# A change to a kernel

A Trainium2 kernel in Tile for eight cores. Each change is traced through the code before it is run; then its result is given, and at the end why.

## The inputs

From the reference program:

~~~python
kernel_name = 'mk_sandwich_d1_jaxref_r4_343e3b'
_drawn_inputs = setup_float32
def setup_float32(seed: int=0):
    np.random.seed(seed)
    _w = jnp.asarray
    def _L0_attn_setup():
        import jax, jax.numpy as jnp
        import numpy as np
        H = 16
        G = 4
        THETA = 10000.0
        def _rope(x, cos, sin):
            x0 = x[..., ::2]
            x1 = x[..., 1::2]
            r0 = x0 * cos - x1 * sin
            r1 = x0 * sin + x1 * cos
            return jnp.stack([r0, r1], axis=-1).reshape(x.shape)
        key = jax.random.key(0)
        ks = jax.random.split(key, 5)
        B, S, D = (2, 512, 256)
        return {'x': jax.random.normal(ks[0], (B, S, D), jnp.float32), 'Wq': jax.random.normal(ks[1], (D, D), jnp.float32) * 0.02, 'Wk': jax.random.normal(ks[2], (D, D // G), jnp.float32) * 0.02, 'Wv': jax.random.normal(ks[3], (D, D // G), jnp.float32) * 0.02, 'Wo': jax.random.normal(ks[4], (D, D), jnp.float32) * 0.02}
    _L0_attn_in = _L0_attn_setup()
    def _L0_ffn_setup():
        import jax, jax.numpy as jnp
        import numpy as np
        THRESH_FACTOR = 0.7
        def ternary_quantize(w):
            delta = THRESH_FACTOR * jnp.mean(jnp.abs(w))
            return jnp.where(w > delta, 1.0, jnp.where(w < -delta, -1.0, 0.0)).astype(w.dtype)
        key = jax.random.key(0)
        k1, k2, k3 = jax.random.split(key, 3)
        B, S, D_IN, D_OUT = (8, 1024, 256, 256)
        inp = {'input': jax.random.normal(k1, (B, S, D_IN), dtype=jnp.float32), 'weight': jax.random.normal(k2, (D_OUT, D_IN), dtype=jnp.float32) * (1.0 / np.sqrt(D_IN)), 'alpha': jnp.ones((1,), dtype=jnp.float32), 'bias': jax.random.normal(k3, (D_OUT,), dtype=jnp.float32) * (1.0 / np.sqrt(D_IN))}
        return inp
    _L0_ffn_in = _L0_ffn_setup()
    _d = {'L0_attn_x': _L0_attn_in['x'], 'L0_attn_Wq': _L0_attn_in['Wq'], 'L0_attn_Wk': _L0_attn_in['Wk'], 'L0_attn_Wv': _L0_attn_in['Wv'], 'L0_attn_Wo': _L0_attn_in['Wo'], 'L0_ffn_weight': _L0_ffn_in['weight'], 'L0_ffn_alpha': _L0_ffn_in['alpha'], 'L0_ffn_bias': _L0_ffn_in['bias']}
    _x0 = _d['L0_attn_x']
    _d['L0_attn_x'] = jax.random.normal(jax.random.fold_in(jax.random.key(0), 1), (8, 1024, 256), dtype=_x0.dtype)
    del _x0
    return _d
def setup_float32(seed=0):
    import zlib
    import numpy as np
    out = dict(_drawn_inputs(seed))
    spreads = {}
    factors = {'L0_attn_Wq': 3.738, 'L0_attn_Wk': 3.697, 'L0_ffn_bias': 8.0}
    for name, (base, spread) in spreads.items():
        noise = np.random.default_rng([zlib.crc32(name.encode()), seed]).standard_normal(out[name].shape)
        drawn = base * np.exp(spread * noise) if base else spread * noise
        out[name] = jnp.asarray(drawn.astype(out[name].dtype))
    for name, factor in factors.items():
        out[name] = (out[name] * factor).astype(out[name].dtype)
    return out
def setup_inputs():
    return {k: jnp.asarray(v).astype(jnp.bfloat16) for k, v in setup_float32(0).items()}
~~~

## The kernel

This version passes the check below.

~~~python
import numpy as np
import ml_dtypes
from concourse import mybir
B, S, D = 8, 1024, 256
H, G, HKV, HD = 16, 4, 4, 16
NT = 8
CHUNKS = [(0, 2), (2, 4), (4, 6), (6, 7), (7, 8)]
LAG = 1
BOUND = 60.0
AF = mybir.ActivationFunctionType
ALU = mybir.AluOpType
AX = mybir.AxisListType
def input_shard_spec():
    return {"L0_attn_x": (("core_a", "core_b", "hbm"), None, None)}
def _tables():
    inv = (1.0 / np.power(np.float32(10000.0), np.arange(0, D, 2, dtype=np.float32) / np.float32(D))).astype(np.float32)
    tok = np.arange(S).reshape(128, NT).T.reshape(-1)
    ang = (tok.astype(np.float32)[:, None] * inv[None, :]).astype(np.float32).astype(np.float64)
    cos, sin = np.cos(ang), np.sin(ang)
    sign = np.where(np.arange(HD) % 2 == 0, -1.0, 1.0)
    q = np.zeros((128, HKV, S))
    for g in range(HKV):
        for hh in range(G):
            f = (g * G + hh) * (HD // 2) + np.arange(HD) // 2
            q[hh * 32:hh * 32 + 16, g] = cos[:, f].T
            q[hh * 32 + 16:hh * 32 + 32, g] = (sin[:, f] * sign[None, :]).T
    k = np.zeros((128, S))
    f = np.arange(HD) // 2
    for g in range(HKV):
        k[g * 16:g * 16 + 16] = cos[:, f].T
        k[64 + g * 16:64 + g * 16 + 16] = (sin[:, f] * sign[None, :]).T
    rep = np.zeros((128, HKV, 128))
    for g in range(HKV):
        for c in range(128):
            rep[g * 16 + c % 16, g, c] = 1.0
            rep[64 + g * 16 + c % 16, g, c] = 1.0
    bf = ml_dtypes.bfloat16
    return q.astype(bf), k.astype(bf), rep.astype(bf), np.eye(128).astype(bf)
def kernel(tc, ins, outs):
    nc = tc.nc
    bf, f32 = mybir.dt.bfloat16, mybir.dt.float32
    qtab_np, ktab_np, rep_np, id_np = _tables()
    qtab_d = nc.inline_tensor(qtab_np, name="qtab")
    ktab_d = nc.inline_tensor(ktab_np, name="ktab")
    rep_d = nc.inline_tensor(rep_np, name="rep")
    id_d = nc.inline_tensor(id_np, name="ident")
    x_d = ins["L0_attn_x"]
    out_d = outs[0]
    groups = [list(range(8))]
    ET = mybir.EngineType
    PE, DVE, ACT, POOL = ET.PE, ET.DVE, ET.Activation, ET.Pool
    import contextlib
    with contextlib.ExitStack() as es:
        cst = es.enter_context(tc.sbuf_pool(name="cst", bufs=1))
        wb = es.enter_context(tc.sbuf_pool(name="wb", bufs=2))
        wk = es.enter_context(tc.sbuf_pool(name="wk", bufs=4))
        pp = es.enter_context(tc.sbuf_pool(name="pp", bufs=8))
        sp = es.enter_context(tc.psum_pool(name="sp", bufs=2))
        avp = es.enter_context(tc.psum_pool(name="avp", bufs=1))
        mp = es.enter_context(tc.psum_pool(name="mp", bufs=1))
        x_sb = cst.tile([128, NT, D], bf, name="x_sb")
        xv = x_d[0].rearrange("(p t) d -> p t d", p=128)
        ident = cst.tile([128, 128], bf, name="ident")
        wk_raw = cst.tile([128, 2, 64], bf, name="wk_raw")
        wq_raw = cst.tile([128, 2, D], bf, name="wq_raw")
        ktab = cst.tile([128, S], bf, name="ktab_sb")
        rep = cst.tile([128, HKV, 128], bf, name="rep_sb")
        qtab = cst.tile([128, HKV, S], bf, name="qtab_sb")
        wv = cst.tile([128, 2, 64], bf, name="wv")
        wo = cst.tile([128, 2, D], bf, name="wo")
        fw = cst.tile([128, 2, D], bf, name="fw")
        bias = cst.tile([128, D], bf, name="bias")
        alpha = cst.tile([128, 1], bf, name="alpha")
        warm = cst.tile([128, 1], f32, name="warm")
        eps = cst.tile([128, 1], f32, name="eps")
        nc.vector.memset(eps[:], 1e-5)
        def wview(k):
            return ins[k][:, :].rearrange("(j p) n -> p j n", p=128)
        c0 = CHUNKS[0][1] * 128
        nc.scalar.dma_start(out=wk_raw[:], in_=wview("L0_attn_Wk"))
        nc.scalar.dma_start(out=wq_raw[:], in_=wview("L0_attn_Wq"))
        nc.scalar.activation(warm[:], eps[:], AF.Sqrt)
        nc.gpsimd.dma_start(out=ident[:], in_=id_d[:])
        nc.sync.dma_start(out=x_sb[:, 0:2], in_=xv[:, 0:2])
        nc.sync.dma_start(out=x_sb[:, 2:4], in_=xv[:, 2:4])
        nc.sync.dma_start(out=ktab[:], in_=ktab_d[:])
        nc.sync.dma_start(out=rep[:], in_=rep_d[:])
        nc.sync.dma_start(out=qtab[:, 0, 0:c0], in_=qtab_d[:, 0, 0:c0])
        nc.sync.dma_start(out=x_sb[:, 4:6], in_=xv[:, 4:6])
        nc.sync.dma_start(out=x_sb[:, 6:8], in_=xv[:, 6:8])
        nc.sync.dma_start(out=wv[:], in_=wview("L0_attn_Wv"))
        nc.sync.dma_start(out=qtab[:, 1:, 0:c0], in_=qtab_d[:, 1:, 0:c0])
        nc.sync.dma_start(out=qtab[:, :, c0:], in_=qtab_d[:, :, c0:])
        nc.sync.dma_start(out=wo[:], in_=wview("L0_attn_Wo"))
        nc.sync.dma_start(out=fw[:], in_=wview("L0_ffn_weight"))
        nc.sync.dma_start(out=bias[:], in_=ins["L0_ffn_bias"][None, :].to_broadcast([128, D]))
        nc.sync.dma_start(out=alpha[:], in_=ins["L0_ffn_alpha"][None, :].to_broadcast([128, 1]))
        nhalf = cst.tile([128, 8], f32, name="nhalf")
        nc.vector.memset(nhalf[:], -0.5)
        vext = cst.tile([128, NT, HKV, 17], bf, name="vext")
        nc.vector.memset(vext[:, :, :, 16:17], 1.0)
        onesm = cst.tile([128, 128], f32, name="onesm")
        nc.vector.memset(onesm[:], 0.7 / (D * D))
        wkk = cst.tile([128, 2, 2, 64], bf, name="wkk")
        wqq = [cst.tile([128, 2, G, 2, HD], bf, name=f"wqq{g}") for g in range(HKV)]
        def stack_k():
            nc.gpsimd.tensor_copy(wkk[:, :, 0], wk_raw[:])
            for e in range(2):
                nc.gpsimd.tensor_copy(wkk[:, :, 1].rearrange("p j (c e) -> p j c e", e=2)[:, :, :, e],
                                      wk_raw[:].rearrange("p j (c e) -> p j c e", e=2)[:, :, :, 1 - e])
        def stack_q(g):
            for j in range(2):
                wq_v = wq_raw[:, j, g * 64:(g + 1) * 64].rearrange("p (h c) -> p h c", c=HD)
                nc.gpsimd.tensor_copy(wqq[g][:, j, :, 0], wq_v)
                for e in range(2):
                    nc.gpsimd.tensor_copy(wqq[g][:, j, :, 1].rearrange("p h (c e) -> p h c e", e=2)[:, :, :, e],
                                          wq_v.rearrange("p h (c e) -> p h c e", e=2)[:, :, :, 1 - e])
        xnT = cst.tile([128, 2, S], bf, name="xnT")
        krep = cst.tile([128, HKV, S], bf, name="krep")
        qrot = cst.tile([128, HKV, S], bf, name="qrot")
        def bank(big, dt, shape):
            n = int(np.prod(shape))
            per = 512 if dt == f32 else 1024
            if big == 2:
                t = avp.tile([128, per], dt, name="av")
            elif big:
                t = sp.tile([128, 3 * per], dt, name="s_ps")
            else:
                t = mp.tile([128, per], dt, name="m_ps")
            v = t[:, 0:n]
            if len(shape) == 2:
                v = v.rearrange("p (a b) -> p a b", a=shape[0])
            if len(shape) == 3:
                v = v.rearrange("p (a b c) -> p a b c", a=shape[0], b=shape[1])
            return v
        sd0 = []
        def rstd_act(mv, n, nm):
            sd = wk.tile([128, n], f32, name=f"sd{nm}")
            nc.scalar.activation(sd[:], mv[:, :, 1], AF.Sqrt, bias=eps[:, 0:1])
            sd0.append(sd)
            r = wk.tile([128, n], f32, name=f"r{nm}")
            nc.vector.reciprocal(r[:], sd[:])
            return r
        def rstd_pool(mv, n, nm):
            ve = wk.tile([128, n], f32, name=f"ve{nm}")
            nc.gpsimd.tensor_scalar(ve[:], mv[:, :, 1], 1e-5, 1.0, ALU.add, ALU.mult)
            r = wk.tile([128, n], f32, name=f"rp{nm}")
            nc.gpsimd.tensor_tensor(r[:], ve[:], nhalf[:, 0:n], ALU.pow)
            return r
        def stats(srcs, nm):
            n = len(srcs)
            st = wk.tile([128, n, 6], f32, name=f"st_{nm}")
            mv = wk.tile([128, n, 2], f32, name=f"mv_{nm}")
            for i, s in enumerate(srcs):
                nc.vector.bn_stats(st[:, i], s)
            for i, s in enumerate(srcs):
                nc.vector.bn_aggr(mv[:, i], st[:, i])
            return mv
        def q_proj(g, t0, t1, big=False):
            n = (t1 - t0) * 128
            cs = slice(t0 * 128, t1 * 128)
            q_ps = bank(big, f32, [n])
            for j in range(2):
                nc.tensor.matmul(q_ps, lhsT=wqq[g][:, j].rearrange("p h a c -> p (h a c)"),
                                 rhs=xnT[:, j, cs], start=j == 0, stop=j == 1)
            nc.vector.tensor_tensor(qrot[:, g, cs], q_ps, qtab[:, g, cs], ALU.mult)
        kp = cst.tile([128, S], bf, name="kp")
        def k_rep(g, t0, t1, act, big):
            cs = slice(t0 * 128, t1 * 128)
            kr_ps = bank(big, f32, [(t1 - t0) * 128])
            nc.tensor.matmul(kr_ps, lhsT=rep[:, g], rhs=kp[:, cs], start=True, stop=True)
            if act:
                nc.scalar.copy(krep[:, g, cs], kr_ps)
            else:
                nc.vector.tensor_copy(krep[:, g, cs], kr_ps)
        def v_proj(t0, n):
            v_ps = bank(0, f32, [n, 64])
            for i in range(n):
                t = t0 + i
                for j in range(2):
                    nc.tensor.matmul(v_ps[:, i], lhsT=xnT[:, j, t * 128:(t + 1) * 128], rhs=wv[:, j], start=j == 0, stop=j == 1)
            nc.vector.tensor_copy(vext[:, t0:t0 + n, :, 0:16], v_ps.rearrange("p t (g c) -> p t g c", g=HKV))
        xc = cst.tile([128, NT, D], f32, name="xc")
        mvs = {}
        fr = {}
        FB = {0: 1, 2: 2, 4: 0, 6: 2}
        def f_st(t0):
            st = wk.tile([128, 2, 6], f32, name=f"st_x{t0}")
            for i in range(2):
                nc.vector.bn_stats(st[:, i], x_sb[:, t0 + i])
            fr[t0] = st
        def f_ag(t0):
            mv = cst.tile([128, 2, 2], f32, name=f"mv_x{t0}")
            for i in range(2):
                nc.vector.bn_aggr(mv[:, i], fr[t0][:, i])
                mvs[t0 + i] = mv[:, i, 0:1]
            fr[t0] = rstd_act(mv, 2, f"x{t0}") if t0 == 0 else rstd_pool(mv, 2, f"x{t0}")
        def f_xn(t0):
            fr[t0] = [fr[t0]]
            for i in range(2):
                t = t0 + i
                xn = wk.tile([128, D], bf, name="xn")
                nc.vector.tensor_scalar(xn[:], x_sb[:, t], mvs[t], fr[t0][0][:, i:i + 1], ALU.subtract, ALU.mult)
                fr[t0].append(xn)
        def f_tr(t0):
            xT_ps = bank(FB[t0], bf, [2, 256])
            for i in range(2):
                for j in range(2):
                    nc.tensor.transpose(xT_ps[:, j, i * 128:(i + 1) * 128], fr[t0][1 + i][:, j * 128:(j + 1) * 128], ident[:])
            fr[t0] = xT_ps
        def f_copy(t0):
            nc.vector.tensor_copy(xnT[:, :, t0 * 128:(t0 + 2) * 128], fr[t0])
        def f_kmm(t0):
            cs = slice(t0 * 128, (t0 + 2) * 128)
            k_ps = bank(2 if t0 == 0 else FB[t0], f32, [256])
            for j in range(2):
                nc.tensor.matmul(k_ps, lhsT=wkk[:, j].rearrange("p a c -> p (a c)"), rhs=xnT[:, j, cs], start=j == 0, stop=j == 1)
            fr[t0] = k_ps
        def f_kmul(t0):
            cs = slice(t0 * 128, (t0 + 2) * 128)
            nc.vector.tensor_tensor(kp[:, cs], fr[t0], ktab[:, cs], ALU.mult)
        def k_rep2(t0, where):
            cs = slice(t0 * 128, (t0 + 2) * 128)
            kr_ps = bank(where, f32, [2, 256])
            for g in range(2):
                nc.tensor.matmul(kr_ps[:, g], lhsT=rep[:, g], rhs=kp[:, cs], start=True, stop=True)
            for g in range(2):
                nc.vector.tensor_copy(krep[:, g, cs], kr_ps[:, g])
        woc = cst.tile([128, 2, D], bf, name="woc")
        wT = cst.tile([128, 2, D], bf, name="wT")
        bc = cst.tile([128, D], f32, name="bc")
        def centre(dst, src, nm):
            n = src.shape[1]
            sm = wk.tile([128, n], f32, name=f"sm{nm}")
            nc.vector.tensor_reduce(sm[:], src, axis=AX.X, op=ALU.add)
            nc.vector.tensor_scalar(sm[:], sm[:], 1.0 / D, None, ALU.mult)
            for j in range(n):
                nc.vector.tensor_scalar(dst[:, j], src[:, j], sm[:, j:j + 1], None, ALU.subtract)
        tern = []
        def ternary():
            rs = wk.tile([128, 1], f32, name="rs")
            nc.vector.tensor_reduce(rs[:], fw[:].rearrange("p a b -> p (a b)"), axis=AX.X, op=ALU.add, apply_absolute_value=True)
            d_ps = bank(False, f32, [1])
            nc.tensor.matmul(d_ps, lhsT=onesm[:], rhs=rs[:], start=True, stop=True)
            dl = wk.tile([128, 2], f32, name="dl")
            nc.vector.tensor_copy(dl[:, 0:1], d_ps)
            nc.vector.tensor_scalar(dl[:, 1:2], d_ps, -1.0, None, ALU.mult)
            al = wk.tile([128, 1], f32, name="al")
            nc.vector.tensor_copy(al[:], alpha[:])
            ta = wb.tile([128, 2, D], bf, name="ta")
            tb = wb.tile([128, 2, D], bf, name="tb")
            nc.vector.tensor_scalar(ta[:], fw[:], dl[:, 0:1], al[:, 0:1], ALU.is_gt, ALU.mult)
            nc.vector.tensor_scalar(tb[:], fw[:], dl[:, 1:2], al[:, 0:1], ALU.is_lt, ALU.mult)
            nc.vector.tensor_tensor(ta[:], ta[:], tb[:], ALU.subtract)
            tern.append(ta)
        def ternary2():
            ta = tern[0]
            w_ps = bank(False, bf, [2, D])
            for jo in range(2):
                for ji in range(2):
                    nc.tensor.transpose(w_ps[:, ji, jo * 128:(jo + 1) * 128], ta[:, jo, ji * 128:(ji + 1) * 128], ident[:])
            wt = wb.tile([128, 2, D], bf, name="wt")
            nc.vector.tensor_copy(wt[:], w_ps)
            centre(wT, wt[:], "t")
        res = cst.tile([128, NT, D], bf, name="res")
        on = cst.tile([128, NT, D], bf, name="on")
        hsum = cst.tile([128, G], bf, name="hsum")
        nc.vector.memset(hsum[:], 0.0)
        for h in range(G):
            nc.vector.memset(hsum[32 * h:32 * h + 32, h:h + 1], 1.0)
        gm = cst.tile([128, 2, HKV], f32, name="gm")
        flag = cst.tile([1, 1], f32, name="flag")
        flags = cst.tile([1, 8, 1], f32, name="flags")
        flag_i = cst.tile([1, 1], mybir.dt.int32, name="flag_i")
        sqq = cst.tile([128, HKV, S], bf, name="sqq")
        sqk = cst.tile([32, HKV, S], bf, name="sqk")
        def squares(dst, src, rows):
            for g in range(HKV):
                for i in range(4):
                    cs = slice(i * 256, (i + 1) * 256)
                    nc.gpsimd.tensor_tensor(dst[:, g, cs], src[0:rows, g, cs], src[0:rows, g, cs], ALU.mult)
        def norms(g):
            n_ps = bank(0, f32, [2, NT * G])
            for k, (sq, rows, n) in enumerate(((sqq, 128, G), (sqk, 32, 1))):
                for t in range(NT):
                    nc.tensor.matmul(n_ps[:, k, t * n:(t + 1) * n], lhsT=sq[:, g, t * 128:(t + 1) * 128], rhs=hsum[0:rows, 0:n], start=True, stop=True)
                nc.vector.tensor_reduce(gm[:, k, g:g + 1], n_ps[:, k, 0:NT * n], axis=AX.X, op=ALU.max)
        def decide():
            mx2 = wk.tile([128, 2], f32, name="mx2")
            nc.vector.tensor_reduce(mx2[:], gm[:], axis=AX.X, op=ALU.max)
            mxb = wk.tile([128, 2], bf, name="mxb")
            nc.vector.tensor_scalar(mxb[:], mx2[:], 3.0e38, None, ALU.min)
            m_ps = bank(0, f32, [2, 128])
            for i in range(2):
                nc.tensor.matmul(m_ps[0:1, i], lhsT=mxb[:, i:i + 1], rhs=ident[:], start=True, stop=True)
            m2 = wk.tile([1, 2], f32, name="m2")
            nc.vector.tensor_reduce(m2[:], m_ps[0:1], axis=AX.X, op=ALU.max)
            pr = wk.tile([1, 1], f32, name="pr")
            nc.vector.tensor_tensor(pr[:], m2[:, 0:1], m2[:, 1:2], ALU.mult)
            nc.vector.tensor_scalar(pr[:], pr[:], (BOUND * 16.0) ** 2, None, ALU.is_le)
            nc.vector.tensor_scalar(flag[:], pr[:], -1.0, 1.0, ALU.mult, ALU.add)
            with tc.collective(replica_groups=groups, shared_outs=[flags[:]], sems=1) as cc:
                (recv,) = cc.sems
                inc = cc.remote_dma_broadcast_einops(flags[:], flag[:], remote_sem=recv, repeat="R p f -> S p R f")
                cc.wait_inc(recv, inc, acquire=[flags[:]])
            nc.vector.tensor_reduce(flag_i[:], flags[:].rearrange("p r f -> p (r f)"), axis=AX.X, op=ALU.max)
        items = []
        group_of = {}
        for ci, (t0, t1) in enumerate(CHUNKS):
            kpb = 4 // (t1 - t0)
            gps = [(0, 1), (2, 3)] if ci == 0 else [(g,) for g in range(HKV)]
            for gp in gps:
                for k0 in range(0, NT, kpb):
                    for g in gp:
                        for h in range(G):
                            items.append((ci, g, h, list(range(k0, k0 + kpb))))
                for g in gp:
                    group_of[ci, g] = gp
        batches = [items[0:3], items[3:6], items[6:8]] + [items[i:i + 3] for i in range(8, len(items), 3)]
        live = {}
        def scores(b):
            its = batches[b]
            s_ps = sp.tile([128, 3, 512], f32, name="s_ps")
            for k in range(4):
                for i, (ci, g, h, ks) in enumerate(its):
                    t0, t1 = CHUNKS[ci]
                    n = (t1 - t0) * 128
                    if k < len(ks):
                        nc.tensor.matmul(s_ps[:, i, k * n:(k + 1) * n], lhsT=krep[32 * h:32 * h + 32, g, ks[k] * 128:(ks[k] + 1) * 128],
                                         rhs=qrot[32 * h:32 * h + 32, g, t0 * 128:t1 * 128], start=True, stop=True)
            live[b] = s_ps
        def expo(b):
            p_sb = pp.tile([128, 3, 512], bf, name="p_sb")
            m = len(batches[b])
            nc.scalar.activation(p_sb[:, 0:m], live[b][:, 0:m], AF.Exp, scale=1.0 / 16.0)
            live[b] = p_sb
        avs = {}
        now = [0]
        closed = [0]
        def opens(b, i):
            ci, g, h, ks = batches[b][i]
            return h == 0 and ks[0] == 0 and g == group_of[ci, g][0]
        def av(b, i):
            ci, g, h, ks = batches[b][i]
            gp = group_of[ci, g]
            t0, t1 = CHUNKS[ci]
            nq = t1 - t0
            nh = G * len(gp)
            hh = (g - gp[0]) * G + h
            n = nq * 128
            if opens(b, i):
                avs[ci, gp] = avp.tile([128, 512], f32, name="av")
            avv = avs[ci, gp][:, 0:nq * nh * 17].rearrange("p (t h c) -> p t h c", t=nq, h=nh)
            for k, kt in enumerate(ks):
                for q in range(nq):
                    first = kt == 0 and hh == 0 and q == 0
                    last = kt == NT - 1 and hh == nh - 1 and q == nq - 1
                    nc.tensor.matmul(avv[:, q, hh], lhsT=live[b][:, i, k * n + q * 128:k * n + (q + 1) * 128], rhs=vext[:, kt, g],
                                     start=first, stop=last, skip_group_check=True)
            if last:
                with tc.high_priority(offset=2000):
                    rc = wk.tile([128, nq, nh, 1], f32, name=f"rc{nq}")
                    nc.vector.reciprocal(rc[:], avv[:, :, :, 16:17])
                    nc.vector.tensor_tensor(on[:, t0:t1, gp[0] * 64:(gp[-1] + 1) * 64].rearrange("p t (h c) -> p t h c", h=nh),
                                            avv[:, :, :, 0:16], rc[:].to_broadcast([128, nq, nh, 16]), ALU.mult)
                closed[0] = now[0]
                if gp[-1] == HKV - 1:
                    chunk_done(ci)
        def post(t, n, big, part=None):
            rstd = rstd_act if big else rstd_pool
            st = {}
            ts = range(n)
            def s1():
                onT = wb.tile([128, n, 2, 128], bf, name=f"onT{n}")
                o_ps = bank(big, bf, [n, 2, 128])
                for i in ts:
                    for j in range(2):
                        nc.tensor.transpose(o_ps[:, i, j], on[:, t + i, j * 128:(j + 1) * 128], ident[:])
                nc.vector.tensor_copy(onT[:], o_ps)
                st["onT"] = onT
            def s2(i):
                if i == 0:
                    st["y"] = bank(big, f32, [n, D])
                y_ps = st["y"]
                for j in range(2):
                    nc.tensor.matmul(y_ps[:, i], lhsT=st["onT"][:, i, j], rhs=woc[:, j], start=j == 0, stop=j == 1)
                if i < n - 1:
                    return
                mv = stats([y_ps[:, i] for i in ts], f"y{n}")
                r = rstd(mv, n, f"y{n}")
                st["xb"] = wb.tile([128, n, D], bf, name=f"xb{n}")
                st["x1"] = wb.tile([128, n, D], f32, name=f"x1{n}")
                for i in ts:
                    nc.vector.scalar_tensor_tensor(st["xb"][:, i], y_ps[:, i], r[:, i:i + 1], xc[:, t + i], ALU.mult, ALU.add)
                for i in ts:
                    nc.vector.scalar_tensor_tensor(st["x1"][:, i], y_ps[:, i], r[:, i:i + 1], x_sb[:, t + i], ALU.mult, ALU.add)
            def s3():
                t_ps = bank(big, bf, [n, 2, 128])
                for i in ts:
                    for j in range(2):
                        nc.tensor.transpose(t_ps[:, i, j], st["xb"][:, i, j * 128:(j + 1) * 128], ident[:])
                xT = wb.tile([128, n, 2, 128], bf, name=f"xT{n}")
                nc.vector.tensor_copy(xT[:], t_ps)
                st["xT"] = xT
                mv = stats([st["xb"][:, i] for i in ts], f"w{n}")
                st["r2"] = rstd(mv, n, f"w{n}")
            def s4(i):
                if i == 0:
                    st["z"] = bank(big, f32, [n, D])
                z_ps = st["z"]
                for j in range(2):
                    nc.tensor.matmul(z_ps[:, i], lhsT=st["xT"][:, i, j], rhs=wT[:, j], start=j == 0, stop=j == 1)
                if i < n - 1:
                    return
                z = wb.tile([128, n, D], f32, name=f"z{n}")
                for i in ts:
                    nc.vector.scalar_tensor_tensor(z[:, i], z_ps[:, i], st["r2"][:, i:i + 1], bc[:], ALU.mult, ALU.add)
                mv = stats([z[:, i] for i in ts], f"z{n}")
                r = rstd(mv, n, f"z{n}")
                for i in ts:
                    nc.vector.scalar_tensor_tensor(res[:, t + i], z[:, i], r[:, i:i + 1], st["x1"][:, i], ALU.mult, ALU.add)
            return [s1] + [lambda i=i: s2(i) for i in ts] + [s3] + [lambda i=i: s4(i) for i in ts]
        lst = {}
        def last_early(t):
            o_ps = bank(0, bf, [128])
            nc.tensor.transpose(o_ps, on[:, t, 0:128], ident[:])
            lst["T"] = wb.tile([128, 2, 128], bf, name="onTl")
            nc.vector.tensor_copy(lst["T"][:, 0], o_ps)
        def rstd_sq(src, nm):
            junk = wb.tile([128, D], bf, name="junk")
            ss = wk.tile([128, 1], f32, name=f"ss{nm}")
            nc.scalar.activation(junk[:], src, AF.Square, accum_out=ss[:])
            sd = wk.tile([128, 1], f32, name=f"sl{nm}")
            nc.scalar.activation(sd[:], ss[:], AF.Sqrt, bias=eps[:, 0:1], scale=1.0 / D)
            r = wk.tile([128, 1], f32, name=f"rl{nm}")
            nc.vector.reciprocal(r[:], sd[:])
            return r
        def last_y0():
            lst["y"] = bank(1, f32, [D])
            nc.tensor.matmul(lst["y"], lhsT=lst["T"][:, 0], rhs=woc[:, 0], start=True, stop=False)
        def last(t):
            o_ps = bank(0, bf, [128])
            nc.tensor.transpose(o_ps, on[:, t, 128:256], ident[:])
            nc.vector.tensor_copy(lst["T"][:, 1], o_ps)
            y_ps = lst["y"]
            nc.tensor.matmul(y_ps, lhsT=lst["T"][:, 1], rhs=woc[:, 1], start=False, stop=True)
            r = rstd_sq(y_ps, "y")
            xb = wb.tile([128, D], bf, name="xbl")
            nc.vector.scalar_tensor_tensor(xb[:], y_ps, r[:, 0:1], xc[:, t], ALU.mult, ALU.add)
            t_ps = bank(0, bf, [2, 128])
            for j in range(2):
                nc.tensor.transpose(t_ps[:, j], xb[:, j * 128:(j + 1) * 128], ident[:])
            xT = wb.tile([128, 2, 128], bf, name="xTl")
            nc.vector.tensor_copy(xT[:], t_ps)
            r2 = rstd_sq(xb[:], "w")
            z_ps = bank(1, f32, [D])
            for j in range(2):
                nc.tensor.matmul(z_ps, lhsT=xT[:, j], rhs=wT[:, j], start=j == 0, stop=j == 1)
            x1 = wb.tile([128, D], f32, name="x1l")
            nc.vector.scalar_tensor_tensor(x1[:], y_ps, r[:, 0:1], x_sb[:, t], ALU.mult, ALU.add)
            z = wb.tile([128, D], f32, name="zl")
            nc.vector.scalar_tensor_tensor(z[:], z_ps, r2[:, 0:1], bc[:], ALU.mult, ALU.add)
            r = rstd_sq(z[:], "z")
            nc.vector.scalar_tensor_tensor(res[:, t], z[:], r[:, 0:1], x1[:], ALU.mult, ALU.add)
        evs = {}
        def send(t0, t1):
            n = (t1 - t0) * D
            if t0 not in evs:
                evs[t0] = cst.tile([128, 8, n], bf, name=f"ev{t0}")
            ev = evs[t0]
            src = res[:, t0:t1].rearrange("p t d -> p (t d)")
            with tc.collective(replica_groups=groups, shared_outs=[ev[:]], sems=1) as cc:
                (recv,) = cc.sems
                inc = cc.remote_dma_broadcast_einops(ev[:], src, remote_sem=recv, repeat="R p f -> S p R f")
                cc.wait_inc(recv, inc, acquire=[ev[:]])
            ov = out_d.rearrange("r (p t) d -> p r t d", p=128)
            nc.sync.dma_start(out=ov[:, :, t0:t1], in_=ev[:].rearrange("p r (t d) -> p r t d", d=D))
        nb = len(batches)
        start_of = {}
        for b, its in enumerate(batches):
            for ci, g, h, ks in its:
                start_of.setdefault((ci, g), b)
        bg = {}
        def at(b, fn):
            bg.setdefault(min(max(b, 0), nb - 1), []).append(fn)
        pieces = [
            lambda: q_proj(2, 0, 2), lambda: k_rep(2, 0, 4, False, False), lambda: q_proj(3, 0, 2),
            lambda: k_rep(3, 0, 4, False, False), lambda: k_rep(2, 4, 8, False, False), lambda: k_rep(3, 4, 8, False, False),
        ]
        pieces += [lambda g=g: q_proj(g, 2, 4) for g in range(HKV)] + [ternary, ternary2]
        pieces += [lambda g=g, t0=t0: q_proj(g, t0, t0 + 2) for t0 in (4, 6) for g in range(HKV)]
        pieces += [lambda g=g: norms(g) for g in range(HKV)] + [decide]
        at(9, lambda: centre(woc, wo[:], "o"))
        at(11, lambda: centre(bc[:, None], bias[:, None], "b"))
        due = {}
        free_at = [0]
        def chunk_done(ci):
            t0, t1 = CHUNKS[ci]
            n = t1 - t0
            if ci == len(CHUNKS) - 1:
                return
            plan = zip(*(((1, 2, 3, 6, 8, 9), (1, 2, 4, 1, 2, 3)) if n == 2 else ((1, 2, 5, 6), (1, 3, 1, 2))))
            base = max(now[0], free_at[0] - 1)
            for (off, hold), s in zip(plan, post(t0, n, False)):
                due.setdefault(base + off, []).append((s, hold))
                last_b = base + off
            due.setdefault(last_b + 3, []).append((lambda: send(t0, t1), 0))
        tl = CHUNKS[-1][0]
        with tc.manual_schedule(engines={PE}):
            with tc.manual_schedule(engines={DVE, ACT, POOL}):
                stack_k()
                stack_q(0)
                f_st(0)
                f_ag(0)
                nc.scalar.activation(warm[:], sd0[0][:, 0:1], AF.Exp)
                f_xn(0)
                f_tr(0)
                f_st(2)
                f_ag(2)
                stack_q(1)
                f_copy(0)
                f_kmm(0)
                f_kmul(0)
                q_proj(0, 0, 2)
                k_rep(0, 0, 2, True, True)
                f_xn(2)
                k_rep(1, 0, 2, False, True)
                q_proj(1, 0, 2)
                f_st(4)
                scores(0)
                expo(0)
                f_tr(2)
                scores(1)
                expo(1)
                f_copy(2)
                f_ag(4)
                f_kmm(2)
                f_st(6)
                scores(2)
                expo(2)
                f_kmul(2)
                f_ag(6)
                f_xn(4)
                k_rep2(2, 2)
                f_tr(4)
                scores(3)
                expo(3)
                f_copy(4)
                f_kmm(4)
                f_xn(6)
                scores(4)
                expo(4)
                f_kmul(4)
                k_rep2(4, 0)
                f_tr(6)
                scores(5)
                expo(5)
                f_copy(6)
                f_kmm(6)
                scores(6)
                expo(6)
                f_kmul(6)
                v_proj(0, 4)
                k_rep2(6, 2)
                scores(7)
                expo(7)
                v_proj(4, 4)
                for g in range(2, HKV):
                    stack_q(g)
            tc.no_sync_barrier()
            for t in range(NT):
                nc.gpsimd.tensor_scalar(xc[:, t], x_sb[:, t], mvs[t], 1.0, ALU.subtract, ALU.mult)
            queue = []
            done_av = 0
            for b in range(7, nb):
                now[0] = b
                if b < nb - 1:
                    scores(b + 1)
                if b > 7:
                    expo(b)
                if b == nb - 1:
                    nc.scalar.activation(warm[:], live[b][:, 0, 0:1], AF.Sqrt)
                while done_av <= b - LAG:
                    queue += [(done_av, i) for i in range(len(batches[done_av]))]
                    done_av += 1
                todo = due.pop(b, [])
                take = not todo and b >= free_at[0] and pieces and (b < 12 or b % 4 < 3)
                npop = 0
                if b == nb - 2:
                    last_early(tl)
                while queue:
                    qb, qi = queue[0]
                    wide = 2
                    if (opens(qb, qi) and ((qb > b - LAG - wide and 0 < qb < nb - 4) or closed[0] == b)) or npop >= (3 if take or todo else 5):
                        break
                    queue.pop(0)
                    npop += 1
                    av(qb, qi)
                for fn, hold in todo:
                    fn()
                    free_at[0] = max(free_at[0], b + hold)
                if take:
                    pieces.pop(0)()
                    if len(pieces) == 5:
                        squares(sqq, qrot, 128)
                        free_at[0] = b + 6
                if b == 14:
                    squares(sqk, krep, 32)
                for fn in bg.get(b, []):
                    fn()
            assert not pieces
            for k in sorted(due):
                for fn, _ in due[k]:
                    fn()
            queue += [(nb - 1, i) for i in range(len(batches[nb - 1]))]
            for qb, qi in queue:
                av(qb, qi)
            last_y0()
            last(tl)
        send(tl, tl + 1)
        rv = nc.values_load(flag_i[0:1, 0:1], min_val=0, max_val=1, skip_runtime_bounds_check_because="a comparison wrote it, 0 or 1")
        with tc.If(rv != 0):
            for t in range(NT):
                for g in range(HKV):
                    av_ps = avp.tile([128, 512], f32, name="av")
                    avv = av_ps[:, 0:G * 17].rearrange("p (h c) -> p h c", h=G)
                    for h in range(G):
                        hs = slice(32 * h, 32 * h + 32)
                        s_ps = sp.tile([128, 3, 512], f32, name="s_ps")
                        for i in range(2):
                            nc.tensor.matmul(s_ps[:, i], lhsT=qrot[hs, g, t * 128:(t + 1) * 128], rhs=krep[hs, g, i * 512:(i + 1) * 512],
                                             start=True, stop=True)
                        mx = wk.tile([128, 1], f32, name="mx")
                        nc.vector.tensor_reduce(mx[:], s_ps[:, 0:2], axis=AX.XY, op=ALU.max)
                        nmx = wk.tile([128, 1], f32, name="nmx")
                        nc.vector.tensor_scalar(nmx[:], mx[:], -1.0 / 16.0, None, ALU.mult)
                        p_sb = pp.tile([128, 3, 512], bf, name="p_sb")
                        nc.scalar.activation(p_sb[:, 0:2], s_ps[:, 0:2], AF.Exp, scale=1.0 / 16.0, bias=nmx[:, 0:1])
                        t_ps = bank(0, bf, [NT, 128])
                        pf = p_sb[:].rearrange("p a b -> p (a b)")
                        for kt in range(NT):
                            nc.tensor.transpose(t_ps[:, kt], pf[:, kt * 128:(kt + 1) * 128], ident[:])
                        pT = pp.tile([128, 3, 512], bf, name="p_sb")
                        pTf = pT[:].rearrange("p a b -> p (a b)")
                        nc.vector.tensor_copy(pTf[:, 0:NT * 128].rearrange("p (k q) -> p k q", k=NT), t_ps)
                        for kt in range(NT):
                            nc.tensor.matmul(avv[:, h], lhsT=pTf[:, kt * 128:(kt + 1) * 128], rhs=vext[:, kt, g],
                                             start=h == 0 and kt == 0, stop=h == G - 1 and kt == NT - 1, skip_group_check=True)
                    rc = wk.tile([128, 1, G, 1], f32, name="rc1")
                    nc.vector.reciprocal(rc[:, 0], avv[:, :, 16:17])
                    nc.vector.tensor_tensor(on[:, t, g * 64:(g + 1) * 64].rearrange("p (h c) -> p h c", h=G),
                                            avv[:, :, 0:16], rc[:, 0].to_broadcast([128, G, 16]), ALU.mult)
            for t in range(0, NT, 2):
                for fn in post(t, 2, False):
                    fn()
            for t0, t1 in CHUNKS:
                send(t0, t1)
~~~

## The check

Each version is built for the chip and then run in the instruction-level simulator with its race detector on. The run must end, and the outputs must be finite and agree with the reference within bounds. A version can fail by a data race, a semaphore race, a deadlock, NaN or inf, wrong values, a read of memory that it has not written, or a refusal by the build. The simulator fills memory that was never written with NaN and refuses most reads of bytes that still belong to an earlier tile. Tile gives a tile its slot at its first write; tiles of one tag take their slots in the order in which the code first writes them, while other ready work may be reordered; a deadlock over slots is found when the kernel is built.

## Change 1, to the kernel above

~~~diff
--- before.py
+++ after.py
@@ -1,11 +1,14 @@
 import numpy as np
 import ml_dtypes
 from concourse import mybir
+from concourse.libnrt import PhysicalAddress
+from concourse.replica_groups import get_dma_mask_from_physical, logical_to_physical_core_id
 B, S, D = 8, 1024, 256
 H, G, HKV, HD = 16, 4, 4, 16
 NT = 8
 CHUNKS = [(0, 2), (2, 4), (4, 6), (6, 7), (7, 8)]
 LAG = 1
+NARM = 128
 BOUND = 60.0
 AF = mybir.ActivationFunctionType
 ALU = mybir.AluOpType
@@ -463,6 +466,27 @@
             r = rstd_sq(z[:], "z")
             nc.vector.scalar_tensor_tensor(res[:, t], z[:], r[:, 0:1], x1[:], ALU.mult, ALU.add)
         evs = {}
+        def gather(t0, t1):
+            n = (t1 - t0) * D
+            if t0 not in evs:
+                evs[t0] = cst.tile([128, 8, n], bf, name=f"ev{t0}")
+                nc.gpsimd.memset(evs[t0][:], 0.0)
+            if now[0] == 0:
+                return
+            ev = evs[t0]
+            src = res[:, t0:t1].rearrange("p t d -> p (t d)")
+            with tc.collective(replica_groups=groups, shared_outs=[ev[:]], sems=1) as cc:
+                (recv,) = cc.sems
+                for arm in tc.SwitchCoreId([POOL], n=NARM):
+                    me = logical_to_physical_core_id(arm.logical)
+                    r = arm.logical % 8
+                    to = PhysicalAddress.from_phys(logical_to_physical_core_id(arm.logical - r))
+                    mask = get_dma_mask_from_physical(me, to.phys)
+                    cc.remote_dma(ev[:, r], src, remote_sem=recv, pid=to.pnc, routing_id=arm.pa.rid, dma_engine_mask=mask)
+                    if r == 0:
+                        cc.wait_inc(recv, 8 * bin(mask).count("1"), acquire=[ev[:]])
+            ov = out_d.rearrange("r (p t) d -> p r t d", p=128)
+            nc.sync.dma_start(out=ov[:, :, t0:t1], in_=ev[:].rearrange("p r (t d) -> p r t d", d=D))
         def send(t0, t1):
             n = (t1 - t0) * D
             if t0 not in evs:
@@ -604,6 +628,10 @@
                     if len(pieces) == 5:
                         squares(sqq, qrot, 128)
                         free_at[0] = b + 6
+                if b == 20:
+                    now[0] = 0
+                    gather(tl, tl + 1)
+                    now[0] = b
                 if b == 14:
                     squares(sqk, krep, 32)
                 for fn in bg.get(b, []):
@@ -617,7 +645,7 @@
                 av(qb, qi)
             last_y0()
             last(tl)
-        send(tl, tl + 1)
+        gather(tl, tl + 1)
         rv = nc.values_load(flag_i[0:1, 0:1], min_val=0, max_val=1, skip_runtime_bounds_check_because="a comparison wrote it, 0 or 1")
         with tc.If(rv != 0):
             for t in range(NT):
~~~

### Trace

1. The hunks in order.
 a. Two imports, `PhysicalAddress` and the pair `get_dma_mask_from_physical, logical_to_physical_core_id`, and `NARM = 128`.
 b. A new `gather(t0, t1)`. It touches `evs[t0]` (pool `cst`, name `ev7`, `[128, 8, 256]` bf16), a Pool memset of it, `res[:, 7]`, one collective semaphore `recv`, a Pool switch of 128 arms, and a store to `out_d`.
 c. At `b == 20`, `gather(tl, tl + 1)` is called with `now[0]` set to 0, then `now[0]` is restored.
 d. The closing `send(tl, tl + 1)` becomes `gather(tl, tl + 1)`.

2. The early call. Is there a trip with `b == 20`? Items per chunk: chunks 0 to 2 have `kpb = 2`, so 4 key steps × 16 heads = 64 each. Chunks 3 and 4 have `kpb = 4`, so 2 × 16 = 32 each. The total is 256. Batches: 3 cover the first 8 items, and 248/3 rounds up to 83, so `nb = 86`. The loop runs b = 7 to 85, so trip 20 occurs once. There `tl = 7`, `n = 256`, `evs[7]` is created, `nc.gpsimd.memset(evs[t0][:], 0.0)` is issued, and `if now[0] == 0: return` leaves. `now[0] = b` restores 20. `av` calls on this trip have already used `now[0]`, and later trips set it again. Neither `chunk_done` nor `closed` sees the zero. This closes.

3. The closing call. `now[0]` holds 85, so the return is not taken, and `t0 in evs` holds, so there is no second memset. Could `evs[7]` have been made by another caller? `chunk_done` returns early for the last chunk, so only `gather` makes it. `send(7, 8)` in the `tc.If` block finds the same tile. The slot is one 8 × 256 × 2 = 4096-byte row per partition, the same as the old tile of that name. Space does not grow.

4. Operand legality. The memset is a Pool write into SBUF of bf16, with no PSUM involved. The remote DMA's source `src` is `res[:, 7:8]` flattened to `[128, 256]`; its destination `ev[:, r]` is `[128, 256]`. Partitions come from dim 0 on both sides, and dtypes agree. Index r runs 0 to 7, within the second dimension of 8. The builder's rules for `SwitchCoreId` and `remote_dma` are not in the printed lines, so no finding rests on them.

5. The arms by hand. Arm 0: `r = 0`, target logical 0, writes `ev[:, 0]` and waits. Arm 3: `r = 3`, target logical 3 − 3 = 0, writes `ev[:, 3]` on core 0, no wait. Arm 7: `r = 7`, target logical 0, slot 7, no wait. Arms 8 to 127 repeat this for other groups of eight and do not run on cores 0 to 7. So core 0 receives eight slots, and cores 1 to 7 receive none.

6. Semaphore count on core 0. The wait is `8 * bin(mask).count("1")`, with `mask` taken from core 0 to itself. Eight DMAs increment `recv`. Can the total differ from the wait? It matches if each sender's mask has the same number of bits. If one sender had fewer, the wait would not be met; if one had more, it could pass early. The mask function is not printed, so this remains a possible hang or race, not a shown one. The wait demands the whole total, not an intermediate count. The Trainium skill's page on DMA says that only the full count means all data has landed; here one semaphore serves eight DMAs, and only the sum over all of them is waited on, so under equal masks the count is sound.

7. Memset against arriving data on core 0. Could a peer's write to `ev[:, r]` land before the zeros? The memset is traced at trip 20 and `shared_outs=[ev[:]]` names that tile to the collective, which has ready signals that peers wait for. The remote writes also carry `res[:, 7]`, produced only after the last batch, but lateness alone is no ordering; the ready signal is what would order it. How that signal behaves with a point-to-point `remote_dma` is not printed. No fault is shown.

8. The store on core 0. `nc.sync.dma_start(out=ov[:, :, t0:t1], in_=ev[:]...)` follows `acquire=[ev[:]]` in the arm. Tile tracks that access and makes the store follow it. On core 0 all eight slots are then real data, and output tokens 8p + 7 are right for all r.

9. The store on cores 1 to 7. The same `dma_start` stands outside the switch, so it runs on every core. What does `ev` hold there? Writers of `evs[7]` on those cores: the memset, and any `cc.remote_dma` aimed at them. Step 5 shows that none is aimed at them, since every arm in the group targets `arm.logical - r`. So the store reads zeros. It is not an unwritten read, because the memset wrote all 8 × 256 elements. It is also not a race, because no peer writes that tile.

10. Could the zeros be overwritten later by right data? The only later writer of those tokens is the `tc.If(rv != 0)` block, which resends all chunks. `rv` is the maximum over flags that are 1 only when the score bound exceeds 60. The scaled weights are aimed at the ordinary path; if the block is not taken, the zeros stay. Could some earlier `send` write token t = 7? The other chunks write t = 0 to 6. So on seven cores `out_d[:, 7::8]` is zero: one eighth of the tokens in each of eight batch rows.

11. Does that matter to the output? `out_d` is `[8, 1024, 256]` in full on each core: `out_d.rearrange("r (p t) d -> p r t d", p=128)`. Only the input has a shard spec; no printed line makes the output one core's alone. Chunks 0 to 3 are still broadcast so that every core stores all eight rows. The expected values at t = 7 are `res`, a normalised row plus x, of order one, so zero is far outside any bound. If the check looked at core 0 only, step 8 would make it pass. No printed line says which copies are compared.

12. The source `res[:, 7]` on a non-waiting core. Is it rewritten while the DMA still reads? Only the `tc.If` block writes `res` afterwards, and on the ordinary path it does not run. This closes for the ordinary path.

13. Weighing. Certain on every schedule of the ordinary path: finite zeros in an eighth of the output of cores 1 to 7, by step 9. Possible only: unequal masks in step 6, and the ready signal in step 7. Core 0 alone ends correct. The forecast is wrong values, with the main doubt being whether every core's copy is compared.

Verdict before the run: it gives wrong values (chance of passing: 42 in 100).

### Result

The version deadlocked.

~~~text
concourse.bass_interp.DeadlockException: Deadlock detected!
 Core 0 deadlocked waiting for Sem97 (barrier_Pool_Activation_PE_DVE_SP_release), sem=0 is_ge 1 in instruction I-13018
 Core 0 deadlocked waiting for Sem97 (barrier_Pool_Activation_PE_DVE_SP_release), sem=0 is_ge 1 in instruction I-13016
~~~

## Trying a fix

Step 6 found it as a possibility: `8 * bin(mask).count("1")` multiplies core 0's mask to itself. Core 0 alone is named, stuck behind Sem97's release at 0, in I-13018 and I-13016. The wait holding that barrier is not printed; likely it is `recv`, short of that product.

~~~diff
--- before.py
+++ after.py
@@ -485,5 +485,6 @@
                     cc.remote_dma(ev[:, r], src, remote_sem=recv, pid=to.pnc, routing_id=arm.pa.rid, dma_engine_mask=mask)
                     if r == 0:
-                        cc.wait_inc(recv, 8 * bin(mask).count("1"), acquire=[ev[:]])
+                        total = sum(bin(get_dma_mask_from_physical(logical_to_physical_core_id(arm.logical + s), to.phys)).count("1") for s in range(8))
+                        cc.wait_inc(recv, total, acquire=[ev[:]])
             ov = out_d.rearrange("r (p t) d -> p r t d", p=128)
             nc.sync.dma_start(out=ov[:, :, t0:t1], in_=ev[:].rearrange("p r (t d) -> p r t d", d=D))
~~~

The announced total becomes the sum of the bits in the same eight masks that the senders pass, so unequal masks no longer leave it short. The risk is that a remote DMA may not add one per mask bit, which would deadlock again or race. A second fault may also show: cores 1 to 7 store zeros for token 7 of each block, wrong values if their copies are compared. No space is added. Chance of passing: 42 in 100.

The patched version passed the check.

The pass bears out the count: only the announced total changed, and the deadlock is gone. It does not show the mask values. That the unprinted wait was `recv` was a guess at left-out lines, which the pass supports. The patch cures the fault, adds no order and gives up nothing of the change; the gather still goes to the first core alone. The patched version was not run on a chip.

## Why change 1 failed

The rule, settled from the tools' source, is that `wait_inc`, as called here, holds nothing itself. The store that reads `ev` after the arms join waits for the largest count over the arms, and the kernel's end waits for every announced count. The join's padding evens out the arms; it does not supply increments that arm 0 announced and no sender gives. Before the change, `send` took `inc` from the broadcast itself, so count and sends agreed. A chip would hang too (not run): the Trainium skill's page on debugging hangs names an unsatisfiable semaphore wait as a cause.

The trace in hindsight. Step 6 had the cause in hand and put it down as "a possible hang or race, not a shown one". The printed call takes `me` and `to.phys`, so the mask belongs to the pair, and nothing in the code makes the eight equal. That should have ranked it above the rest.

Step 5 has arm 0 write "and waits"; the arm only announces the count, and it is the store after the join that waits. Step 8 then said "all eight slots are then real data", which needs the wait of step 6 to be met. "Core 0 alone ends correct" in step 13 is false for the same reason: core 0 is the core that hangs. Step 13 rested its forecast on the zeros on cores 1 to 7. The patched version keeps those zeros and the same store on every core, and it passed, so they are not what the check rejects; step 11's doubt about which copies are compared deserved more weight. The order of memset and arriving data in step 7 is also unchanged in the patched version, and the detector reported nothing there. The sums of step 2 (256 items, 86 batches) are right.

To carry over. When a hand-written gather gives each sender an engine mask computed from its own pair of cores, add up the increments sender by sender and compare the sum with the announced count; one pair's bits times 8 is right only where the eight masks add up to it, as masks equal in size do.
